# A change to a kernel

A Trainium2 kernel in raw Bass. Each change is traced through the code before it is run; then its result is given, and at the end why.

## The inputs

From the reference program:

~~~python
kernel_name = 'mk_xattn_seq_d1_seqx_r2_d9de99'
~~~

The reference program's inputs, by name, type and shape:

~~~text
x: float32 [16, 512, 1024]
ctx_2048: float32 [16, 512, 1024]
L0_xattn_theta_w: float32 [256, 512]
L0_xattn_theta_b: float32 [256]
L0_xattn_phi_w: float32 [256, 512]
L0_xattn_phi_b: float32 [256]
L0_xattn_g_w: float32 [256, 512]
L0_xattn_g_b: float32 [256]
L0_xattn_w_w: float32 [512, 256]
L0_xattn_w_b: float32 [512]
L0_xattn_bn_gamma: float32 [512]
L0_xattn_bn_beta: float32 [512]
L0_xattn_bn_mean: float32 [512]
L0_xattn_bn_var: float32 [512]
~~~

## The kernel

This version passes the check below.

~~~python
from contextlib import ExitStack
import concourse.bass as bass
from concourse import mybir
F32 = mybir.dt.float32
F32R = mybir.dt.float32r
BF16 = mybir.dt.bfloat16
ALU = mybir.AluOpType
ACT = mybir.ActivationFunctionType
P = 128
EPS = 1e-5
def xattn_kernel(nc, x, ctx_in, theta_w, theta_b, phi_w, phi_b, g_w, g_b, w_w, w_b,
                 bn_gamma, bn_beta, bn_mean, bn_var, out):
    B, C, N = x.shape
    CI = theta_w.shape[0]
    KC = C // P
    KI = CI // P
    HALF = 512
    NH = N // HALF
    CH = N // P
    QT = 4
    QN = N // QT
    NK = C // 32
    RING = 4
    assert CH * 32 == QN and NH * HALF == N
    ROW0 = [sum((KC - r) * P for r in range(i)) for i in range(KC)]
    UPPER = ROW0[-1] + P
    BANK_OF_ROW = [0, 1, 2, 2]
    BANK_SPAN = [(ROW0[0], ROW0[1]), (ROW0[1], ROW0[2]), (ROW0[2], UPPER)]
    LOWER = [(3, 2), (2, 1), (3, 1), (1, 0), (2, 0), (3, 0)]
    T_BANK = [0, 1, 2, 0]
    Q_BANK = [1, 2]
    T_ORDER = [3, 2, 1, 0]
    NW = 5
    SETUP_GROUPS = 10
    G_S, G_LOW, G_TH, G_OUT = 0, 1, 3, 7
    GROUPS = G_OUT + KC * NH
    def seq(b, pos):
        return b * GROUPS + (SETUP_GROUPS + pos)
    with ExitStack() as ctx:
        def sb(name, shape, dt=F32):
            return ctx.enter_context(nc.sbuf_tensor(name, shape, dt))
        def sem(name):
            return ctx.enter_context(nc.semaphore(name))
        x_sb = [sb(f"x_sb{p}", [P, KC, N]) for p in range(2)]
        ctx_sb = sb("ctx_sb", [P, NK, QN])
        ctxT = sb("ctxT", [P, RING, C])
        ctxT_hi = sb("ctxT_hi", [P, CH, C], F32R)
        ctxT_lo = sb("ctxT_lo", [P, CH, C], F32R)
        x_hi = sb("x_hi", [P, KC, N], F32R)
        x_lo = sb("x_lo", [P, KC, N], F32R)
        th_hi = sb("th_hi", [P, KI, N], F32R)
        th_lo = sb("th_lo", [P, KI, N], F32R)
        gram_hi = sb("gram_hi", [P, UPPER], F32R)
        gram_lo = sb("gram_lo", [P, UPPER], F32R)
        low_hi = sb("low_hi", [P, len(LOWER), P], F32R)
        low_lo = sb("low_lo", [P, len(LOWER), P], F32R)
        stage = sb("stage", [P, UPPER])
        t_hi = sb("t_hi", [P, KC, CI], F32R)
        t_lo = sb("t_lo", [P, KC, CI], F32R)
        q_hi = sb("q_hi", [P, KI, C], F32R)
        q_lo = sb("q_lo", [P, KI, C], F32R)
        wt_hi = sb("wt_hi", [P, KC, CI], F32R)
        wt_lo = sb("wt_lo", [P, KC, CI], F32R)
        wp_hi = sb("wp_hi", [P, KC, CI], F32R)
        wp_lo = sb("wp_lo", [P, KC, CI], F32R)
        z_hi = sb("z_hi", [P, KC, C], F32R)
        z_lo = sb("z_lo", [P, KC, C], F32R)
        phi_nat = sb("phi_nat", [P, KI, C])
        zb_row = sb("zb_row", [P, C])
        bp_row = sb("bp_row", [P, CI])
        ctx_sum = sb("ctx_sum", [P, C])
        sum_hi = sb("sum_hi", [P, C], F32R)
        sum_lo = sb("sum_lo", [P, C], F32R)
        ident = sb("ident", [P, P])
        ones_r = sb("ones_r", [P, P], F32R)
        junk = sb("junk", [P, KI, C], BF16)
        s_col = sb("s_col", [P, KC])
        p1_raw = sb("p1_raw", [P, KI])
        p1 = sb("p1", [P, KI])
        vec_rows = sb("vec_rows", [5 * KC + 3 * KI, P])
        vec_cols = sb("vec_cols", [P, 5 * KC + 3 * KI])
        bt_col, bp_col, bg_col = (vec_cols[:, 5 * KC + i * KI:5 * KC + (i + 1) * KI] for i in range(3))
        nbp_col = sb("nbp_col", [P, KI])
        tmp = sb("tmp", [P, 8, KC])
        const = sb("const", [P, KC])
        scale = sb("scale", [P, KC])
        g_nat = x_sb[1][:, 0, :].rearrange("p (k c) -> p k c", k=KI)
        w_nat = x_sb[1][:, 1, :].rearrange("p (m c) -> p m c", m=KC)
        ws_nat = x_sb[1][:, 2, :].rearrange("p (m c) -> p m c", m=KC)
        wsT = x_sb[1][:, 3, :].rearrange("p (k o) -> p k o", k=KI)
        theta_nat = stage[:, 0:KI * C].rearrange("p (k c) -> p k c", k=KI)
        bg_wide = stage[:, KI * C:KI * C + KI * P].rearrange("p (k c) -> p k c", k=KI)
        gbank = [ctx.enter_context(nc.psum_tensor(f"gbank{i}", [P, HALF], F32)) for i in range(3)]
        wbank = [ctx.enter_context(nc.psum_tensor(f"wbank{i}", [P, HALF], F32)) for i in range(NW)]
        def bank(pos):
            return wbank[(SETUP_GROUPS + pos) % NW]
        in_w1, in_w2, in_w3, in_vec, in_bp = (sem(n) for n in ("in_w1", "in_w2", "in_w3", "in_vec", "in_bp"))
        in_w4 = sem("in_w4")
        in_ctx = sem("in_ctx")
        in_x = [sem(f"in_x{p}") for p in range(2)]
        stored = sem("stored")
        ident_done, ones_done = sem("ident_done"), sem("ones_done")
        vec_step = sem("vec_step")
        vec_turned = sem("vec_turned")
        root_done = sem("root_done")
        wide_done = sem("wide_done")
        zb_done, zb_taken = sem("zb_done"), sem("zb_taken")
        split_hi = sem("split_hi")
        ctxT_made = sem("ctxT_made")
        ctxT_hi_made = sem("ctxT_hi_made")
        ctxT_lo_made = sem("ctxT_lo_made")
        ctxT_used = sem("ctxT_used")
        sum_split = sem("sum_split")
        x_hi_made, x_lo_made = sem("x_hi_made"), sem("x_lo_made")
        gram_chunk = sem("gram_chunk")
        gram_row = sem("gram_row")
        gram_f32 = sem("gram_f32")
        gram_hi_made, gram_lo_made = sem("gram_hi_made"), sem("gram_lo_made")
        low_hi_made, low_lo_made = sem("low_hi_made"), sem("low_lo_made")
        s_made = sem("s_made")
        th_hi_made, th_lo_made = sem("th_hi_made"), sem("th_lo_made")
        t_done, t_taken, t_hi_made, t_lo_made = (sem(n) for n in ("t_done", "t_taken", "t_hi_made", "t_lo_made"))
        q_done, q_taken, q_hi_made, q_lo_made = (sem(n) for n in ("q_done", "q_taken", "q_hi_made", "q_lo_made"))
        work_done = sem("work_done")
        work_free = sem("work_free")
        out_made = sem("out_made")
        def f(ap):
            return ap.bitcast(F32)
        def upper(tile, j, i):
            at = ROW0[j] + (i - j) * P
            return tile[:, at:at + P]
        def gram_block(up, low, j, i):
            return upper(up, j, i) if j <= i else low[:, LOWER.index((j, i)), :]
        def batches(eng, body):
            with_pairs = (B - 2) // 2
            with eng.Fori(0, with_pairs) as t:
                body(2 * t, t, 0, True, True)
                body(2 * t + 1, t, 1, True, True)
            body(B - 2, B // 2 - 1, 0, True, False)
            body(B - 1, B // 2 - 1, 1, False, False)
        block = ctx.enter_context(nc.Block())
        @block.sync
        def _(sp):
            def load_ctx(b):
                src = ctx_in[b].rearrange("(k q) (a n) -> a q k n", q=32, a=QT)
                for a in range(QT):
                    sp.dma_start(ctx_sb[32 * a:32 * a + 32, :, :], src[a]).then_inc(in_ctx, 16)
            def load_x(b, par):
                sp.dma_start(x_sb[par][:, :, :], x[b].rearrange("(m p) n -> p m n", p=P)).then_inc(in_x[par], 16)
            sp.dma_start(w_nat, w_w.rearrange("(m p) c -> p m c", p=P)).then_inc(in_w1, 16)
            row = 0
            for v in (w_b, bn_gamma, bn_beta, bn_mean, bn_var, theta_b, phi_b, g_b):
                rows = v.shape[0] // P
                sp.dma_start(vec_rows[row:row + rows, :], v.rearrange("(m p) -> m p", p=P)).then_inc(in_vec, 16)
                row += rows
            sp.dma_start(g_nat, g_w.rearrange("(k p) c -> p k c", p=P)).then_inc(in_w2, 16)
            load_ctx(0)
            sp.dma_start(phi_nat[:, :, :], phi_w.rearrange("(k p) c -> p k c", p=P)).then_inc(in_w3, 16)
            sp.dma_start(theta_nat, theta_w.rearrange("(k p) c -> p k c", p=P)).then_inc(in_w4, 16)
            sp.dma_start(bp_row[:, :], phi_b.partition_broadcast(P)).then_inc(in_bp, 16)
            load_x(0, 0)
            sp.wait_ge(ctxT_made, CH)
            load_ctx(1)
            sp.wait_ge(work_done, SETUP_GROUPS - 4)
            sp.wait_ge(zb_done, 1)
            load_x(1, 1)
            def body(b, half, par, nxt, nxt2):
                if nxt2:
                    sp.wait_ge(ctxT_made, CH * b + 2 * CH)
                    load_ctx(b + 2)
                for m in range(KC):
                    sp.wait_ge(out_made, b * (KC * NH) + NH * (m + 1))
                    sp.dma_start(out[b].rearrange("(m p) n -> m p n", p=P)[m], x_sb[par][:, m, :]).then_inc(stored, 16)
                if nxt2:
                    sp.wait_ge(stored, b * (16 * KC) + 16 * KC)
                    load_x(b + 2, par)
            batches(sp, body)
            sp.wait_ge(stored, 16 * KC * B)
        @block.gpsimd
        def _(pool):
            nc.gpsimd.memset(ident[:, :], 0.0).then_inc(ident_done, 1)
            pool.wait_ge(ident_done, 1)
            nc.gpsimd.affine_select(out=ident[:, :], in_=ident[:, :], compare_op=ALU.not_equal, fill=1.0, base=0,
                                    pattern=[[-1, P]], channel_multiplier=1).then_inc(ident_done, 1)
            nc.gpsimd.memset(ones_r[:, :].bitcast(F32), 1.0).then_inc(ones_done, 1)
            def prep_ctx(b):
                for c in range(CH):
                    src = ctxT[:, c % RING, :]
                    pool.wait_ge(ctxT_hi_made, CH * b + (c + 1))
                    nc.gpsimd.tensor_tensor(ctxT_lo[:, c, :], src, f(ctxT_hi[:, c, :]),
                                            ALU.subtract).then_inc(ctxT_lo_made, 1)
                    if c == 0:
                        nc.gpsimd.tensor_copy(ctx_sum[:, :], src).then_inc(ctxT_used, 1)
                    else:
                        pool.wait_ge(ctxT_used, CH * b + c)
                        if c == CH - 1:
                            nc.gpsimd.tensor_tensor(sum_hi[:, :], ctx_sum[:, :], src, ALU.add).then_inc(sum_split, 1)
                        nc.gpsimd.tensor_tensor(ctx_sum[:, :], ctx_sum[:, :], src, ALU.add).then_inc(ctxT_used, 1)
                pool.wait_ge(ctxT_used, CH * b + CH)
                pool.wait_ge(sum_split, 2 * b + 1)
                nc.gpsimd.tensor_tensor(sum_lo[:, :], ctx_sum[:, :], f(sum_hi[:, :]), ALU.subtract).then_inc(sum_split, 1)
            def prep_x(b, par):
                for k in range(KC):
                    pool.wait_ge(x_hi_made, KC * b + (k + 1))
                    nc.gpsimd.tensor_tensor(x_lo[:, k, :], x_sb[par][:, k, :], f(x_hi[:, k, :]),
                                            ALU.subtract).then_inc(x_lo_made, 1)
            prep_ctx(0)
            prep_x(0, 0)
            def body(b, half, par, nxt, nxt2):
                if nxt:
                    prep_ctx(b + 1)
                    prep_x(b + 1, 1 - par)
            batches(pool, body)
        @block.scalar
        def _(act):
            def hi(dst, src, sem_):
                nc.scalar.activation(dst, src, ACT.Copy).then_inc(sem_, 1)
            def ctx_hi(b, c):
                act.wait_ge(ctxT_made, CH * b + (c + 1))
                hi(ctxT_hi[:, c, :], ctxT[:, c % RING, :], ctxT_hi_made)
            def prep_x(b, half, par):
                act.wait_ge(in_x[par], 16 * half + 16)
                for k in range(KC):
                    hi(x_hi[:, k, :], x_sb[par][:, k, :], x_hi_made)
            act.wait_ge(vec_step, 2)
            nc.scalar.activation(tmp[:, 1, :], tmp[:, 0, :], ACT.Sqrt).then_inc(root_done, 1)
            for c in range(CH):
                ctx_hi(0, c)
            for g in range(KC):
                act.wait_ge(work_done, 3 + g)
                hi(z_hi[:, g, :], wbank[(2 + g) % NW][:, :], split_hi)
            for g, dst in ((6, wp_hi[:, 0:2, :]), (7, wp_hi[:, 2:4, :]), (8, wt_hi[:, 0:2, :]), (9, wt_hi[:, 2:4, :])):
                act.wait_ge(work_done, g + 1)
                hi(dst, wbank[g % NW][:, :].rearrange("p (k c) -> p k c", k=2), split_hi)
            prep_x(0, 0, 0)
            def body(b, half, par, nxt, nxt2):
                if nxt:
                    for c in range(CH - 1):
                        act.wait_ge(gram_chunk, (CH - 1) * b + (c + 1))
                        ctx_hi(b + 1, c)
                for i, (a, z) in enumerate(BANK_SPAN):
                    act.wait_ge(gram_row, 3 * b + (i + 1))
                    hi(stage[:, a:z], gbank[i][:, 0:z - a], gram_f32)
                if nxt:
                    ctx_hi(b + 1, CH - 1)
                for g in range(2):
                    act.wait_ge(work_done, seq(b, G_LOW + g + 1))
                    hi(low_hi[:, 3 * g:3 * g + 3, :],
                       bank(G_LOW + g)[:, 0:3 * P].rearrange("p (j c) -> p j c", j=3), low_hi_made)
                def theta(m):
                    for h in range(NH):
                        act.wait_ge(work_done, seq(b, G_TH + NH * m + h + 1))
                        nc.scalar.activation(th_hi[:, m, h * HALF:(h + 1) * HALF], bank(G_TH + NH * m + h)[:, :],
                                             ACT.Identity, bias=bt_col[:, m:m + 1]).then_inc(th_hi_made, 1)
                theta(0)
                for r, m in enumerate(T_ORDER):
                    act.wait_ge(t_taken, KC * b + (r + 1))
                    hi(t_hi[:, m, :], stage[:, r * CI:(r + 1) * CI], t_hi_made)
                for k in range(KI):
                    act.wait_ge(q_taken, KI * b + (k + 1))
                    hi(q_hi[:, k, :], stage[:, k * C:(k + 1) * C], q_hi_made)
                theta(1)
                if nxt:
                    prep_x(b + 1, half + (1 if par else 0), 1 - par)
            batches(act, body)
        @block.vector
        def _(dve):
            steps = [0]
            def chain(ins):
                steps[0] += 1
                ins.then_inc(vec_step, 1)
                dve.wait_ge(vec_step, steps[0])
            def transpose_chunk(b, c, free):
                if free:
                    dve.wait_ge(ctxT_used, CH * b + (c + 1 - RING))
                nc.vector.transpose(ctxT[:, c % RING, :].rearrange("p (k q) -> p k q", q=32),
                                    ctx_sb[:, :, 32 * c:32 * c + 32]).then_inc(ctxT_made, 1)
            dve.wait_ge(vec_turned, 1)
            chain(nc.vector.tensor_copy(vec_cols[:, :], gbank[1][:, 0:5 * KC + 3 * KI]))
            wb_, gamma_, beta_, mean_, var_ = (vec_cols[:, i * KC:(i + 1) * KC] for i in range(5))
            ve, root, r0, r2, r3, r4, wm = (tmp[:, i, :] for i in range(7))
            chain(nc.vector.tensor_scalar(ve, var_, EPS, None, ALU.add))
            dve.wait_ge(root_done, 1)
            chain(nc.vector.reciprocal(r0, root))
            chain(nc.vector.tensor_tensor(r2, r0, r0, ALU.mult))
            chain(nc.vector.tensor_tensor(r3, r2, ve, ALU.mult))
            chain(nc.vector.tensor_scalar(r4, r3, -0.5, 1.5, ALU.mult, ALU.add))
            chain(nc.vector.tensor_tensor(r2, r0, r4, ALU.mult))
            chain(nc.vector.tensor_tensor(scale[:, :], r2, gamma_, ALU.mult))
            chain(nc.vector.tensor_tensor(wm, wb_, mean_, ALU.subtract))
            chain(nc.vector.tensor_tensor(r3, wm, scale[:, :], ALU.mult))
            chain(nc.vector.tensor_tensor(const[:, :], r3, beta_, ALU.add))
            nc.vector.tensor_scalar(nbp_col[:, :], bp_col[:, :], float(N), None, ALU.mult).then_inc(wide_done, 1)
            dve.wait_ge(in_w1, 16)
            for m in range(KC):
                nc.vector.tensor_scalar(ws_nat[:, m, :], w_nat[:, m, :], scale[:, m:m + 1], 1.0 / N,
                                        ALU.mult, ALU.mult).then_inc(wide_done, 1)
            dve.wait_ge(ones_done, 1)
            for k in range(KI):
                nc.vector.tensor_scalar(bg_wide[:, k, :], f(ones_r[:, :]), bg_col[:, k:k + 1], None,
                                        ALU.mult).then_inc(wide_done, 1)
            for k in range(KI):
                dve.wait_ge(work_done, k + 1)
                nc.vector.tensor_copy(wsT[:, k, :], wbank[k][:, :]).then_inc(work_free, 1)
            dve.wait_ge(in_ctx, 16 * QT)
            for c in range(CH):
                transpose_chunk(0, c, c >= RING)
            for g in range(KC):
                dve.wait_ge(split_hi, g + 1)
                nc.vector.tensor_tensor(z_lo[:, g, :], wbank[(2 + g) % NW][:, :], f(z_hi[:, g, :]),
                                        ALU.subtract).then_inc(work_free, 1)
            dve.wait_ge(zb_done, 1)
            nc.vector.tensor_copy(zb_row[:, :], gbank[0][:, :]).then_inc(zb_taken, 1)
            for g, dh, dl in ((6, wp_hi[:, 0:2, :], wp_lo[:, 0:2, :]), (7, wp_hi[:, 2:4, :], wp_lo[:, 2:4, :]),
                              (8, wt_hi[:, 0:2, :], wt_lo[:, 0:2, :]), (9, wt_hi[:, 2:4, :], wt_lo[:, 2:4, :])):
                dve.wait_ge(split_hi, g - 1)
                nc.vector.tensor_tensor(dl, wbank[g % NW][:, :].rearrange("p (k c) -> p k c", k=2), f(dh),
                                        ALU.subtract).then_inc(work_free, 1)
            dve.wait_ge(in_bp, 16)
            def body(b, half, par, nxt, nxt2):
                dve.wait_ge(work_done, seq(b, G_S + 1))
                s_all = bank(G_S)
                for i in range(KC):
                    nc.vector.tensor_tensor_reduce(junk[:, 0, i * P:(i + 1) * P], s_all[:, i * P:(i + 1) * P], ident[:, :], 1.0, 0.0,
                                                   ALU.mult, ALU.add, s_col[:, i:i + 1]).then_inc(s_made, 1)
                for k in range(KI):
                    if k == 1:
                        dve.wait_ge(s_made, 7 * b + KC)
                    ins = nc.vector.tensor_tensor_reduce(junk[:, 1 - k, :], s_all[:, :], phi_nat[:, k, :], 1.0, 0.0,
                                                         ALU.mult, ALU.add, p1_raw[:, k:k + 1])
                    ins.then_inc(s_made, 1)
                dve.wait_ge(s_made, 7 * b + 6)
                nc.vector.tensor_tensor(p1[:, :], p1_raw[:, :], nbp_col[:, :], ALU.add).then_inc(s_made, 1)
                dve.wait_ge(s_made, 7 * b + 7)
                dve.sem_inc(work_free, 1)
                if nxt:
                    dve.wait_ge(in_ctx, b * (16 * QT) + 32 * QT)
                    for c in range(CH):
                        transpose_chunk(b + 1, c, True)
                for i, (a, z) in enumerate(BANK_SPAN):
                    dve.wait_ge(gram_f32, 3 * b + (i + 1))
                    nc.vector.tensor_copy(gram_hi[:, a:z], stage[:, a:z]).then_inc(gram_hi_made, 1)
                    dve.wait_ge(gram_hi_made, 3 * b + (i + 1))
                    nc.vector.tensor_tensor(gram_lo[:, a:z], stage[:, a:z], f(gram_hi[:, a:z]),
                                            ALU.subtract).then_inc(gram_lo_made, 1)
                for g in range(2):
                    dve.wait_ge(low_hi_made, 2 * b + (g + 1))
                    nc.vector.tensor_tensor(low_lo[:, 3 * g:3 * g + 3, :],
                                            bank(G_LOW + g)[:, 0:3 * P].rearrange("p (j c) -> p j c", j=3),
                                            f(low_hi[:, 3 * g:3 * g + 3, :]),
                                            ALU.subtract).then_inc(low_lo_made, 1)
                    dve.wait_ge(low_lo_made, 2 * b + (g + 1))
                    dve.sem_inc(work_free, 1)
                def theta(m):
                    for h in range(NH):
                        dve.wait_ge(th_hi_made, KI * NH * b + (NH * m + h + 1))
                        cols = slice(h * HALF, (h + 1) * HALF)
                        nc.vector.scalar_tensor_tensor(out=th_lo[:, m, cols], in0=bank(G_TH + NH * m + h)[:, :],
                                                       scalar=bt_col[:, m:m + 1], in1=f(th_hi[:, m, cols]),
                                                       op0=ALU.add, op1=ALU.subtract).then_inc(th_lo_made, 1)
                theta(0)
                def t_lo_part(r):
                    m = T_ORDER[r]
                    dve.wait_ge(t_hi_made, KC * b + (r + 1))
                    nc.vector.tensor_tensor(t_lo[:, m, :], stage[:, r * CI:(r + 1) * CI], f(t_hi[:, m, :]),
                                            ALU.subtract).then_inc(t_lo_made, 1)
                for r, m in enumerate(T_ORDER):
                    dve.wait_ge(t_done, KC * b + (r + 1))
                    nc.vector.scalar_tensor_tensor(out=stage[:, r * CI:(r + 1) * CI], in0=bp_row[:, :],
                                                   scalar=s_col[:, m:m + 1],
                                                   in1=gbank[T_BANK[r]][:, 0:CI],
                                                   op0=ALU.mult, op1=ALU.add).then_inc(t_taken, 1)
                    if r > 0:
                        t_lo_part(r - 1)
                t_lo_part(KC - 1)
                def q_lo_part(k):
                    dve.wait_ge(q_hi_made, KI * b + (k + 1))
                    nc.vector.tensor_tensor(q_lo[:, k, :], stage[:, k * C:(k + 1) * C], f(q_hi[:, k, :]),
                                            ALU.subtract).then_inc(q_lo_made, 1)
                for k in range(KI):
                    dve.wait_ge(q_done, KI * b + (k + 1))
                    nc.vector.scalar_tensor_tensor(out=stage[:, k * C:(k + 1) * C], in0=zb_row[:, :],
                                                   scalar=p1[:, k:k + 1], in1=gbank[Q_BANK[k]][:, :],
                                                   op0=ALU.mult, op1=ALU.add).then_inc(q_taken, 1)
                    if k > 0:
                        q_lo_part(k - 1)
                q_lo_part(KI - 1)
                theta(1)
                dve.wait_ge(th_lo_made, KI * NH * b + KI * NH)
                dve.sem_inc(work_free, KI * NH)
                for m in range(KC):
                    for h in range(NH):
                        pos = G_OUT + NH * m + h
                        cols = slice(h * HALF, (h + 1) * HALF)
                        dve.wait_ge(work_done, seq(b, pos + 1))
                        nc.vector.scalar_tensor_tensor(out=x_sb[par][:, m, cols], in0=bank(pos)[:, :],
                                                       scalar=const[:, m:m + 1], in1=x_sb[par][:, m, cols],
                                                       op0=ALU.add, op1=ALU.add).then_inc(out_made, 1)
                        dve.wait_ge(out_made, b * (KC * NH) + (NH * m + h + 1))
                        dve.sem_inc(work_free, 1)
            batches(dve, body)
        @block.tensor
        def _(pe):
            def mm(dst, lhsT, rhs, start, stop):
                return nc.tensor.matmul(dst, lhsT, rhs, start=start, stop=stop, skip_group_check=True)
            def setup():
                pe.wait_ge(ident_done, 2)
                pe.wait_ge(in_vec, 16 * 8)
                rows = 5 * KC + 3 * KI
                nc.tensor.transpose(gbank[1][:, 0:rows], vec_rows[:, :], ident[0:rows, 0:rows]).then_inc(vec_turned, 1)
                pe.wait_ge(wide_done, 1 + KC)
                for k in range(KI):
                    for m in range(KC):
                        ins = nc.tensor.transpose(wbank[k][:, m * P:(m + 1) * P], ws_nat[:, m, k * P:(k + 1) * P],
                                                  ident[:, :])
                    ins.then_inc(work_done, 1)
                pe.wait_ge(in_w2, 16)
                pe.wait_ge(work_free, KI)
                for j in range(KC):
                    for k in range(KI):
                        ins = nc.tensor.matmul(wbank[(2 + j) % NW][:, :], g_nat[:, k, j * P:(j + 1) * P], wsT[:, k, :],
                                               start=k == 0, stop=k == KI - 1)
                    ins.then_inc(work_done, 1)
                pe.wait_ge(wide_done, 1 + KC + KI)
                for k in range(KI):
                    ins = nc.tensor.matmul(gbank[0][:, :], bg_wide[:, k, :], wsT[:, k, :], start=k == 0,
                                           stop=k == KI - 1)
                ins.then_inc(zb_done, 1)
                for name, nat, first in ((in_w3, phi_nat, 6), (in_w4, theta_nat, 8)):
                    pe.wait_ge(name, 16)
                    for g in range(2):
                        pe.wait_ge(work_free, first + g - NW + 1)
                        for j in range(2):
                            for k in range(KI):
                                c = 2 * g + j
                                ins = nc.tensor.transpose(
                                    wbank[(first + g) % NW][:, j * CI + k * P:j * CI + (k + 1) * P],
                                    nat[:, k, c * P:(c + 1) * P], ident[:, :])
                        ins.then_inc(work_done, 1)
            setup()
            pe.wait_ge(zb_taken, 1)
            def body(b, half, par, nxt, nxt2):
                def own(pos):
                    pe.wait_ge(work_free, seq(b, pos - NW + 1))
                own(G_S)
                pe.wait_ge(sum_split, 2 * b + 2)
                mm(bank(G_S)[:, :], ones_r[:, :], sum_hi[:, :], True, False)
                mm(bank(G_S)[:, :], ones_r[:, :], sum_lo[:, :], False, True).then_inc(work_done, 1)
                for c in range(CH):
                    pe.wait_ge(ctxT_lo_made, CH * b + (c + 1))
                    for i in range(KC):
                        base = 0 if i < 3 else ROW0[3] - ROW0[2]
                        dst = gbank[BANK_OF_ROW[i]][:, base:base + C - i * P]
                        h_i = ctxT_hi[:, c, i * P:(i + 1) * P]
                        l_i = ctxT_lo[:, c, i * P:(i + 1) * P]
                        mm(dst, h_i, ctxT_hi[:, c, i * P:], c == 0 and i < 3, False)
                        mm(dst, h_i, ctxT_lo[:, c, i * P:], False, False)
                        ins = mm(dst, l_i, ctxT_hi[:, c, i * P:], False, c == CH - 1)
                        if c == CH - 1 and i != 2:
                            ins.then_inc(gram_row, 1)
                    if c < CH - 1:
                        ins.then_inc(gram_chunk, 1)
                def theta(m, ks):
                    for k in ks:
                        if k == 0:
                            for h in range(NH):
                                own(G_TH + NH * m + h)
                        if m == 0:
                            pe.wait_ge(x_lo_made, KC * b + (k + 1))
                        w_h, w_l = wt_hi[:, k, m * P:(m + 1) * P], wt_lo[:, k, m * P:(m + 1) * P]
                        for w, src in ((w_h, x_hi), (w_h, x_lo), (w_l, x_hi)):
                            for h in range(NH):
                                last = k == KC - 1 and w is w_l
                                ins = mm(bank(G_TH + NH * m + h)[:, :], w, src[:, k, h * HALF:(h + 1) * HALF],
                                         k == 0 and src is x_hi and w is w_h, last)
                                if last:
                                    ins.then_inc(work_done, 1)
                def t_block(r):
                    m = T_ORDER[r]
                    dst = gbank[T_BANK[r]][:, 0:CI]
                    for j in range(KC):
                        g_h, g_l = gram_block(gram_hi, low_hi, j, m), gram_block(gram_lo, low_lo, j, m)
                        mm(dst, g_h, wp_hi[:, j, :], j == 0, False)
                        mm(dst, g_h, wp_lo[:, j, :], False, False)
                        ins = mm(dst, g_l, wp_hi[:, j, :], False, j == KC - 1)
                    ins.then_inc(t_done, 1)
                theta(0, (0, 1))
                pe.wait_ge(gram_f32, 3 * b + 3)
                for g in range(2):
                    own(G_LOW + g)
                    for n in range(3):
                        j, i = LOWER[3 * g + n]
                        ins = nc.tensor.transpose(bank(G_LOW + g)[:, n * P:(n + 1) * P], upper(stage, i, j), ident[:, :])
                    ins.then_inc(work_done, 1)
                theta(0, (2, 3))
                pe.wait_ge(gram_lo_made, 3 * b + 3)
                t_block(0)
                pe.wait_ge(low_lo_made, 2 * b + 1)
                t_block(1)
                t_block(2)
                pe.wait_ge(low_lo_made, 2 * b + 2)
                pe.wait_ge(t_taken, KC * b + 1)
                t_block(3)
                theta(1, (0, 1))
                pe.wait_ge(t_taken, KC * b + 3)
                for r, j in enumerate(T_ORDER):
                    pe.wait_ge(t_lo_made, KC * b + (r + 1))
                    for k in range(KI):
                        dst = gbank[Q_BANK[k]][:, :]
                        t_h, t_l = t_hi[:, j, k * P:(k + 1) * P], t_lo[:, j, k * P:(k + 1) * P]
                        mm(dst, t_h, z_hi[:, j, :], r == 0, False)
                        mm(dst, t_h, z_lo[:, j, :], False, False)
                        ins = mm(dst, t_l, z_hi[:, j, :], False, r == KC - 1)
                        if r == KC - 1:
                            ins.then_inc(q_done, 1)
                theta(1, (2, 3))
                def out_part(m, k):
                    if k == 0:
                        for h in range(NH):
                            own(G_OUT + NH * m + h)
                    q_h, q_l = q_hi[:, k, m * P:(m + 1) * P], q_lo[:, k, m * P:(m + 1) * P]
                    for w, src in ((q_h, th_hi), (q_h, th_lo), (q_l, th_hi)):
                        for h in range(NH):
                            last = k == KI - 1 and w is q_l
                            ins = mm(bank(G_OUT + NH * m + h)[:, :], w, src[:, k, h * HALF:(h + 1) * HALF],
                                     k == 0 and src is th_hi and w is q_h, last)
                            if last:
                                ins.then_inc(work_done, 1)
                pe.wait_ge(q_lo_made, KI * b + 1)
                out_part(0, 0)
                out_part(1, 0)
                pe.wait_ge(q_lo_made, KI * b + 2)
                pe.wait_ge(th_lo_made, KI * NH * b + KI * NH)
                out_part(0, 1)
                out_part(1, 1)
                for m in (2, 3):
                    out_part(m, 0)
                    out_part(m, 1)
            batches(pe, body)
_INS = ['x', 'ctx_2048', 'L0_xattn_theta_w', 'L0_xattn_theta_b', 'L0_xattn_phi_w', 'L0_xattn_phi_b',
        'L0_xattn_g_w', 'L0_xattn_g_b', 'L0_xattn_w_w', 'L0_xattn_w_b', 'L0_xattn_bn_gamma',
        'L0_xattn_bn_beta', 'L0_xattn_bn_mean', 'L0_xattn_bn_var']
_OUT = ((16, 512, 1024), 'float32')
def kernel(**inputs):
    import numpy as _np
    import concourse.bacc as _bacc
    from concourse import mybir as _mybir
    from concourse.bass_utils import run_bass_kernel_spmd as _run
    nc = _bacc.Bacc("TRN2", target_bir_lowering=False, num_devices=1, dynamic_dma_scratch_size=1024)
    arrays, args = {}, []
    for name in _INS:
        a = _np.ascontiguousarray(inputs[name])
        arrays[f"in_{name}_dram"] = a
        args.append(nc.dram_tensor(f"in_{name}_dram", a.shape, _mybir.dt.from_np(a.dtype), kind="ExternalInput").ap())
    shape, dtype = _OUT
    args.append(nc.dram_tensor("out_0_dram", shape, _mybir.dt.from_np(_np.dtype(dtype)), kind="ExternalOutput").ap())
    xattn_kernel(nc, *args)
    r = _run(nc, [arrays], core_ids=[0])
    return r.results[0]["out_0_dram"]
~~~

## The check

Each version is built for the chip and then run in the instruction-level simulator with its race detector on. The run must end, and the outputs must be finite and agree with the reference within bounds. A version can fail by a data race, a semaphore race, a deadlock, NaN or inf, wrong values, a read of memory that it has not written, or a refusal by the build. The simulator fills memory that was never written with NaN and refuses most reads of bytes that still belong to an earlier tile.

## Change 1, to the kernel above

~~~diff
--- before.py
+++ after.py
@@ -21,6 +21,7 @@
     QN = N // QT
     NK = C // 32
     RING = 4
+    EARLY = 6
     assert CH * 32 == QN and NH * HALF == N
     ROW0 = [sum((KC - r) * P for r in range(i)) for i in range(KC)]
     UPPER = ROW0[-1] + P
@@ -116,14 +117,13 @@
         gram_row = sem("gram_row")
         gram_f32 = sem("gram_f32")
         gram_hi_made, gram_lo_made = sem("gram_hi_made"), sem("gram_lo_made")
-        low_hi_made, low_lo_made = sem("low_hi_made"), sem("low_lo_made")
+        low_hi_made = sem("low_hi_made")
         s_made = sem("s_made")
-        th_hi_made, th_lo_made = sem("th_hi_made"), sem("th_lo_made")
+        th_hi_made = sem("th_hi_made")
         t_done, t_taken, t_hi_made, t_lo_made = (sem(n) for n in ("t_done", "t_taken", "t_hi_made", "t_lo_made"))
         q_done, q_taken, q_hi_made, q_lo_made = (sem(n) for n in ("q_done", "q_taken", "q_hi_made", "q_lo_made"))
         work_done = sem("work_done")
         work_free = sem("work_free")
-        out_made = sem("out_made")
         def f(ap):
             return ap.bitcast(F32)
         def upper(tile, j, i):
@@ -169,7 +169,7 @@
                     sp.wait_ge(ctxT_made, CH * b + 2 * CH)
                     load_ctx(b + 2)
                 for m in range(KC):
-                    sp.wait_ge(out_made, b * (KC * NH) + NH * (m + 1))
+                    sp.wait_ge(work_free, seq(b, G_OUT + NH * (m + 1)))
                     sp.dma_start(out[b].rearrange("(m p) n -> m p n", p=P)[m], x_sb[par][:, m, :]).then_inc(stored, 16)
                 if nxt2:
                     sp.wait_ge(stored, b * (16 * KC) + 16 * KC)
@@ -183,12 +183,15 @@
             nc.gpsimd.affine_select(out=ident[:, :], in_=ident[:, :], compare_op=ALU.not_equal, fill=1.0, base=0,
                                     pattern=[[-1, P]], channel_multiplier=1).then_inc(ident_done, 1)
             nc.gpsimd.memset(ones_r[:, :].bitcast(F32), 1.0).then_inc(ones_done, 1)
-            def prep_ctx(b):
+            def prep_ctx(b, first=False):
                 for c in range(CH):
                     src = ctxT[:, c % RING, :]
-                    pool.wait_ge(ctxT_hi_made, CH * b + (c + 1))
-                    nc.gpsimd.tensor_tensor(ctxT_lo[:, c, :], src, f(ctxT_hi[:, c, :]),
-                                            ALU.subtract).then_inc(ctxT_lo_made, 1)
+                    if first:
+                        pool.wait_ge(ctxT_made, c + 1)
+                    else:
+                        pool.wait_ge(ctxT_hi_made, CH * b + (c + 1))
+                        nc.gpsimd.tensor_tensor(ctxT_lo[:, c, :], src, f(ctxT_hi[:, c, :]),
+                                                ALU.subtract).then_inc(ctxT_lo_made, 1)
                     if c == 0:
                         nc.gpsimd.tensor_copy(ctx_sum[:, :], src).then_inc(ctxT_used, 1)
                     else:
@@ -204,7 +207,7 @@
                     pool.wait_ge(x_hi_made, KC * b + (k + 1))
                     nc.gpsimd.tensor_tensor(x_lo[:, k, :], x_sb[par][:, k, :], f(x_hi[:, k, :]),
                                             ALU.subtract).then_inc(x_lo_made, 1)
-            prep_ctx(0)
+            prep_ctx(0, first=True)
             prep_x(0, 0)
             def body(b, half, par, nxt, nxt2):
                 if nxt:
@@ -235,14 +238,12 @@
             prep_x(0, 0, 0)
             def body(b, half, par, nxt, nxt2):
                 if nxt:
-                    for c in range(CH - 1):
+                    for c in range(EARLY):
                         act.wait_ge(gram_chunk, (CH - 1) * b + (c + 1))
                         ctx_hi(b + 1, c)
                 for i, (a, z) in enumerate(BANK_SPAN):
                     act.wait_ge(gram_row, 3 * b + (i + 1))
                     hi(stage[:, a:z], gbank[i][:, 0:z - a], gram_f32)
-                if nxt:
-                    ctx_hi(b + 1, CH - 1)
                 for g in range(2):
                     act.wait_ge(work_done, seq(b, G_LOW + g + 1))
                     hi(low_hi[:, 3 * g:3 * g + 3, :],
@@ -253,6 +254,9 @@
                         nc.scalar.activation(th_hi[:, m, h * HALF:(h + 1) * HALF], bank(G_TH + NH * m + h)[:, :],
                                              ACT.Identity, bias=bt_col[:, m:m + 1]).then_inc(th_hi_made, 1)
                 theta(0)
+                if nxt:
+                    for c in range(EARLY, CH):
+                        ctx_hi(b + 1, c)
                 for r, m in enumerate(T_ORDER):
                     act.wait_ge(t_taken, KC * b + (r + 1))
                     hi(t_hi[:, m, :], stage[:, r * CI:(r + 1) * CI], t_hi_made)
@@ -303,8 +307,15 @@
                 dve.wait_ge(work_done, k + 1)
                 nc.vector.tensor_copy(wsT[:, k, :], wbank[k][:, :]).then_inc(work_free, 1)
             dve.wait_ge(in_ctx, 16 * QT)
+            def first_lo(c):
+                dve.wait_ge(ctxT_hi_made, c + 1)
+                nc.vector.tensor_tensor(ctxT_lo[:, c, :], ctxT[:, c % RING, :], f(ctxT_hi[:, c, :]),
+                                        ALU.subtract).then_inc(ctxT_lo_made, 1)
             for c in range(CH):
                 transpose_chunk(0, c, c >= RING)
+                if c > 0:
+                    first_lo(c - 1)
+            first_lo(CH - 1)
             for g in range(KC):
                 dve.wait_ge(split_hi, g + 1)
                 nc.vector.tensor_tensor(z_lo[:, g, :], wbank[(2 + g) % NW][:, :], f(z_hi[:, g, :]),
@@ -318,6 +329,10 @@
                                         ALU.subtract).then_inc(work_free, 1)
             dve.wait_ge(in_bp, 16)
             def body(b, half, par, nxt, nxt2):
+                if nxt:
+                    dve.wait_ge(in_ctx, b * (16 * QT) + 32 * QT)
+                    for c in range(EARLY):
+                        transpose_chunk(b + 1, c, True)
                 dve.wait_ge(work_done, seq(b, G_S + 1))
                 s_all = bank(G_S)
                 for i in range(KC):
@@ -325,18 +340,12 @@
                                                    ALU.mult, ALU.add, s_col[:, i:i + 1]).then_inc(s_made, 1)
                 for k in range(KI):
                     if k == 1:
-                        dve.wait_ge(s_made, 7 * b + KC)
+                        dve.wait_ge(s_made, 6 * b + KC)
                     ins = nc.vector.tensor_tensor_reduce(junk[:, 1 - k, :], s_all[:, :], phi_nat[:, k, :], 1.0, 0.0,
                                                          ALU.mult, ALU.add, p1_raw[:, k:k + 1])
                     ins.then_inc(s_made, 1)
-                dve.wait_ge(s_made, 7 * b + 6)
-                nc.vector.tensor_tensor(p1[:, :], p1_raw[:, :], nbp_col[:, :], ALU.add).then_inc(s_made, 1)
-                dve.wait_ge(s_made, 7 * b + 7)
-                dve.sem_inc(work_free, 1)
-                if nxt:
-                    dve.wait_ge(in_ctx, b * (16 * QT) + 32 * QT)
-                    for c in range(CH):
-                        transpose_chunk(b + 1, c, True)
+                dve.wait_ge(s_made, 6 * b + 6)
+                nc.vector.tensor_tensor(p1[:, :], p1_raw[:, :], nbp_col[:, :], ALU.add).then_inc(work_free, 1)
                 for i, (a, z) in enumerate(BANK_SPAN):
                     dve.wait_ge(gram_f32, 3 * b + (i + 1))
                     nc.vector.tensor_copy(gram_hi[:, a:z], stage[:, a:z]).then_inc(gram_hi_made, 1)
@@ -348,17 +357,18 @@
                     nc.vector.tensor_tensor(low_lo[:, 3 * g:3 * g + 3, :],
                                             bank(G_LOW + g)[:, 0:3 * P].rearrange("p (j c) -> p j c", j=3),
                                             f(low_hi[:, 3 * g:3 * g + 3, :]),
-                                            ALU.subtract).then_inc(low_lo_made, 1)
-                    dve.wait_ge(low_lo_made, 2 * b + (g + 1))
-                    dve.sem_inc(work_free, 1)
+                                            ALU.subtract).then_inc(work_free, 1)
                 def theta(m):
                     for h in range(NH):
                         dve.wait_ge(th_hi_made, KI * NH * b + (NH * m + h + 1))
                         cols = slice(h * HALF, (h + 1) * HALF)
                         nc.vector.scalar_tensor_tensor(out=th_lo[:, m, cols], in0=bank(G_TH + NH * m + h)[:, :],
                                                        scalar=bt_col[:, m:m + 1], in1=f(th_hi[:, m, cols]),
-                                                       op0=ALU.add, op1=ALU.subtract).then_inc(th_lo_made, 1)
+                                                       op0=ALU.add, op1=ALU.subtract).then_inc(work_free, 1)
                 theta(0)
+                if nxt:
+                    for c in range(EARLY, CH):
+                        transpose_chunk(b + 1, c, True)
                 def t_lo_part(r):
                     m = T_ORDER[r]
                     dve.wait_ge(t_hi_made, KC * b + (r + 1))
@@ -377,6 +387,7 @@
                     dve.wait_ge(q_hi_made, KI * b + (k + 1))
                     nc.vector.tensor_tensor(q_lo[:, k, :], stage[:, k * C:(k + 1) * C], f(q_hi[:, k, :]),
                                             ALU.subtract).then_inc(q_lo_made, 1)
+                dve.wait_ge(work_free, seq(b, G_S + 1))
                 for k in range(KI):
                     dve.wait_ge(q_done, KI * b + (k + 1))
                     nc.vector.scalar_tensor_tensor(out=stage[:, k * C:(k + 1) * C], in0=zb_row[:, :],
@@ -386,8 +397,6 @@
                         q_lo_part(k - 1)
                 q_lo_part(KI - 1)
                 theta(1)
-                dve.wait_ge(th_lo_made, KI * NH * b + KI * NH)
-                dve.sem_inc(work_free, KI * NH)
                 for m in range(KC):
                     for h in range(NH):
                         pos = G_OUT + NH * m + h
@@ -395,9 +404,7 @@
                         dve.wait_ge(work_done, seq(b, pos + 1))
                         nc.vector.scalar_tensor_tensor(out=x_sb[par][:, m, cols], in0=bank(pos)[:, :],
                                                        scalar=const[:, m:m + 1], in1=x_sb[par][:, m, cols],
-                                                       op0=ALU.add, op1=ALU.add).then_inc(out_made, 1)
-                        dve.wait_ge(out_made, b * (KC * NH) + (NH * m + h + 1))
-                        dve.sem_inc(work_free, 1)
+                                                       op0=ALU.add, op1=ALU.add).then_inc(work_free, 1)
             batches(dve, body)
         @block.tensor
         def _(pe):
@@ -442,10 +449,6 @@
             def body(b, half, par, nxt, nxt2):
                 def own(pos):
                     pe.wait_ge(work_free, seq(b, pos - NW + 1))
-                own(G_S)
-                pe.wait_ge(sum_split, 2 * b + 2)
-                mm(bank(G_S)[:, :], ones_r[:, :], sum_hi[:, :], True, False)
-                mm(bank(G_S)[:, :], ones_r[:, :], sum_lo[:, :], False, True).then_inc(work_done, 1)
                 for c in range(CH):
                     pe.wait_ge(ctxT_lo_made, CH * b + (c + 1))
                     for i in range(KC):
@@ -460,6 +463,11 @@
                             ins.then_inc(gram_row, 1)
                     if c < CH - 1:
                         ins.then_inc(gram_chunk, 1)
+                    if c == CH - 3:
+                        own(G_S)
+                        pe.wait_ge(sum_split, 2 * b + 2)
+                        mm(bank(G_S)[:, :], ones_r[:, :], sum_hi[:, :], True, False)
+                        mm(bank(G_S)[:, :], ones_r[:, :], sum_lo[:, :], False, True).then_inc(work_done, 1)
                 def theta(m, ks):
                     for k in ks:
                         if k == 0:
@@ -495,10 +503,10 @@
                 theta(0, (2, 3))
                 pe.wait_ge(gram_lo_made, 3 * b + 3)
                 t_block(0)
-                pe.wait_ge(low_lo_made, 2 * b + 1)
+                pe.wait_ge(work_free, seq(b, G_LOW + 1))
                 t_block(1)
                 t_block(2)
-                pe.wait_ge(low_lo_made, 2 * b + 2)
+                pe.wait_ge(work_free, seq(b, G_LOW + 2))
                 pe.wait_ge(t_taken, KC * b + 1)
                 t_block(3)
                 theta(1, (0, 1))
@@ -530,7 +538,7 @@
                 out_part(0, 0)
                 out_part(1, 0)
                 pe.wait_ge(q_lo_made, KI * b + 2)
-                pe.wait_ge(th_lo_made, KI * NH * b + KI * NH)
+                pe.wait_ge(work_free, seq(b, G_TH + KI * NH))
                 out_part(0, 1)
                 out_part(1, 1)
                 for m in (2, 3):
~~~

### Trace

1. Hunks, in order.
- `EARLY = 6` is added.
- Semaphores `low_lo_made`, `th_lo_made` and `out_made` are removed.
- The SP store now waits on `work_free >= seq(b, G_OUT + NH*(m+1))`.
- Pool `prep_ctx(0, first=True)` waits on `ctxT_made` and no longer writes `ctxT_lo` for batch 0.
- ACT: `ctx_hi(b+1, c)` for c 0..5 runs early; c 6, 7 run after `theta(0)`.
- DVE setup: `first_lo` writes `ctxT_lo` for batch 0.
- DVE body: transposes 0..5 of b+1 move to the top and 6, 7 after `theta(0)`; `s_made` counts 6 per batch; p1, low_lo, th_lo and out increment `work_free` directly; a new self-wait precedes the q loop.
- PE: the G_S matmuls move inside the gram loop at `c == CH - 3`; three waits move to `work_free`.

2. Constants. C=512, N=1024, so KC=4, NH=2, CH=8, RING=4, QN=256. `CI = theta_w.shape[0]` = 256 gives KI=2. GROUPS = 7+8 = 15, and seq(b,pos) = 15b+10+pos. `gram_chunk` gets 7 increments per batch.

3. `work_free` count. Setup gives 2 (wsT) + 4 (z_lo) + 4 = 10. Each batch gives p1 1, low 2, theta(0) 2, theta(1) 2, out 8, which is 15 and equals GROUPS. All increments come from DVE, in position order 0, 1-2, 3-4, 5-6, 7-14.
- PE `seq(b, G_LOW+1)` = 15b+12 is p1 plus low g=0; 15b+13 adds g=1.
- `seq(b, G_TH+4)` = 15b+17 follows all four th_lo writes.
- SP m=0 waits for 15b+19, positions 7 and 8; m=3 waits for 15b+25, the last out write.
- `own(G_TH+2)` needs 15b+11, the p1 increment. p1 waits `s_made >= 6b+6`, so all six reads of `bank(G_S)` are complete before reuse.
The thresholds all match their producers.

4. `s_made`: 4+2 increments per batch. The waits 6b+4 and 6b+6 agree. The read of `p1` as a scalar is covered by `dve.wait_ge(work_free, seq(b, G_S + 1))`.

5. Setup for batch 0: does the ring progress? DVE `transpose_chunk(0, 4, True)` needs `ctxT_used >= 1`. Pool c=0 needs only `ctxT_made >= 1`, then copies and increments. `first_lo(c-1)` needs `ctxT_hi_made >= c`, and ACT needs only `ctxT_made`. No cycle arises here.

6. Ring overwrite in setup. Before the change `ctxT_used` implied ACT's read of the slot, since Pool waited on `ctxT_hi_made`. Now it does not. Is ACT's read of slot 0 ordered before transpose 4? DVE passes `dve.wait_ge(ctxT_hi_made, 1)` in `first_lo(0)`, issued after transpose 1 and before transpose 4, which closes it. In general `first_lo(c-4)` precedes transpose c.
The read of slot 0 by `first_lo(0)` and the write by transpose 4 are both on DVE, with no wait on `ctxT_lo_made` between them. The Trainium skill, page "PSUM — Partial Sum Buffer", states that the VectorE queue is strict FIFO, and several DVE instructions lie between the two. Whether the detector flags this same-engine write-after-read the Trainium skill does not say. It stands as a possible race.

7. Ring overwrite at the top of DVE body 0. `transpose_chunk(1, c, True)` waits `ctxT_used >= 8 + c - 3`. c=0 needs 5, and slot 0 last held chunk 4. ACT's read of chunk 4 is ordered by `first_lo(4)`, and every `first_lo` precedes the body. c=3 needs 8, which Pool reaches in `prep_ctx(0)`. `in_ctx >= 128` needs `load_ctx(1)`, issued after `ctxT_made >= 8`. Transposes 0..3 can proceed.

8. DVE body 0, c=4 and 5. c=4 needs `ctxT_used >= 9`, Pool's c=0 of `prep_ctx(1)`. Pool first runs `prep_x(0, 0)`, fed by ACT's setup, then waits `ctxT_hi_made >= 9`. ACT waits `gram_chunk >= 1` and `ctxT_made >= 9`. PE's gram chunk 0 of batch 0 needs `zb_taken` and `ctxT_lo_made >= 1`, both given by DVE setup. c=5 needs `ctxT_used >= 10`, through `gram_chunk >= 2`. Both are reachable.

9. PE batch 0 at c=5. `own(G_S)` needs `work_free >= 6`, met in setup. `sum_split >= 2` comes from the end of `prep_ctx(0)`. The two matmuls read `sum_hi` and `sum_lo`, with `work_done` reaching 11. Progress holds for b=0.

10. Does Pool overwrite `sum_hi` for batch 1 before PE has read it? Pool writes it at c=7 after `ctxT_hi_made >= 16`. ACT's `ctx_hi(1, 7)` now follows `act.wait_ge(gram_row, ...)` and `theta(0)` with `work_done >= seq(0, 5)` = 15, which is past the G_S increment at 11. Ordered. The same waits cover the overwrite of `ctxT_hi[:, 6:8]`: `gram_row >= 3b+3` marks the last gram matmul.

11. `ctxT_lo` overwrite, c 0..5 of b+1: Pool follows `ctxT_hi_made`, which follows `gram_chunk >= 7b+c+1`. For c=5 that increment sits on the last gram matmul of chunk 5, issued before the G_S pair. PE's reads of that chunk are finished.

12. Late transposes, DVE after `theta(0)`. b=0, c=6 needs `ctxT_used >= 11` (chunk 2 of batch 1), c=7 needs 12. Pool reaches these from ACT's early copies, which need only `gram_chunk >= 4` and transposes 0..3. ACT then runs `ctx_hi(1, 6)`, waiting `ctxT_made >= 15`. DVE's `theta(0)` needs `th_hi_made` 1 and 2, which ACT issues before that wait. The chain resolves. ACT then moves on to `t_taken`, which DVE gives after the transposes.

13. Batch 1 and the middle trip b=7. PE gram chunk c needs `ctxT_lo_made >= 8b+c+1`. Batch 0's eight increments come from DVE, later ones from Pool. Can a Pool increment fill a batch-0 wait? Pool's first needs `ctxT_hi_made >= 9`, hence `ctxT_made >= 9`, from the transpose issued after `first_lo(7)` on DVE; in FIFO order all eight DVE increments precede it. PE at c=5 needs `sum_split >= 2b+2`: Pool finishes `prep_ctx(b)` during body b-1, after step 12's copies. Pool's `prep_x(b)` follows, needing ACT's `prep_x` at the end of its body b-1. DVE top of body 7: c=0 needs `ctxT_used >= 61`, met by `prep_ctx(7)` reaching 64. `in_ctx >= 64*9` needs `load_ctx(8)` in SP body 6, after `ctxT_made >= 64`, made in DVE body 6. SP body 6 starts once body 5's stores pass `work_free >= 100`. No cycle.

14. `ctx_sb` reload: `ctxT_made >= CH*b + 2*CH` still counts all eight transposes, including the late pair. Slot reuse for b≥1: Pool's `ctxT_used` follows `ctxT_hi_made` and its own `ctxT_lo` read on the same partitions.

15. Bank of G_S in PE body b: `own(G_S)` needs 15b+6, the out write at position 10 of b-1, the same bank modulo 5. It is distinct from the gbank group being accumulated, so `start=True` clears no gram bits. Last trip b=15: `nxt` is false, no transposes, final `work_free` is 250, matching SP's 15·15+25.

16. `junk` and `s_col` across batches: the removed `s_made` wait is replaced by the q-loop self-wait on `work_free`, which follows p1 and thus all six reduces. `first_lo` writes F32R from DVE with both inputs at partition 0, legal in form.

17. Weighing. No certain fault is found: counts agree and no wait cycle appears. The riskiest new access is the setup overwrite of a `ctxT` slot by `transpose_chunk(0, c, True)`. ACT's read is closed by `dve.wait_ge(ctxT_hi_made, c + 1)` in `first_lo`; DVE's own read rests on queue order, leaving a possible race report. The forecast is a pass.

Verdict before the run: it passes the check (chance of passing: 62 in 100).

### Result

The version failed with a data race.

~~~text
RaceCondition: Single-core race (core 0)
WRITE(ctx_sum) without proper synchronization with prior op READ(ctx_sum) which is Pool instruction #18, but this WRITE is only synchronized with Pool instructions through #17.
Prior Instruction I-274 :  PL TensorTensor wait:S[sum_split]>=1 out=[dt.float32r@sum_lo_set:[[512, 128], [1, 512]]] in=[dt.float32@ctx_sum_set:[[512, 128], [1, 512]], dt.float32@sum_hi_set:[[512, 128], [1, 512]]] op=AluOpType.subtract  update:S[sum_split]++1
Current Instruction I-298 :  PL TensorCopy out=[dt.float32@ctx_sum_set:[[512, 128], [1, 512]]] in=[dt.float32@ctxT_set:[[2048, 128], [1, 512]]]  update:S[ctxT_used]++1
~~~

## Trying a fix

The message sets Pool's `tensor_copy` into `ctx_sum` (I-298) against Pool's earlier `sum_lo` subtract (I-274, #18), which reads `ctx_sum`. Synchronization reaches only #17, likely the last `ctx_sum` add, covered by `ctxT_used >= 8`. No Pool wait counts the subtract's own increment, `sum_split` 2. Formerly PE waited for `sum_split >= 2*b + 2` before gram chunk 0, so `gram_chunk`, ACT's `ctxT_hi_made` and Pool's next wait carried that order. The change moved the G_S pair and its wait behind chunk 5, after the `gram_chunk` increments that release the early copies. Pool must wait for `sum_split >= 2*b` before the copy that opens batch `b`. Waiting there keeps the moved matmuls. Later writes of `sum_hi` and `sum_lo` remain ordered through `work_done`.

~~~diff
--- before.py
+++ after.py
@@ -194,4 +194,6 @@
                                                 ALU.subtract).then_inc(ctxT_lo_made, 1)
                     if c == 0:
+                        if not first:
+                            pool.wait_ge(sum_split, 2 * b)
                         nc.gpsimd.tensor_copy(ctx_sum[:, :], src).then_inc(ctxT_used, 1)
                     else:
~~~

For batch 1 the wait needs count 2, and for batch 15 count 30; each is the preceding batch's completed subtract. Pool alone increments `sum_split` and has already issued those instructions, so no cycle or changed count follows. The setup's DVE overwrites of `ctxT` come before the reported write without a report. The remaining risk is a fault hidden in later batches, such as one in the direct `work_free` increments, but their counts match. Chance of passing: 85 in 100.

The patched version passed the check.

The run confirms that the wait removes the reported race and adds no deadlock; the patched version was not run on a chip. It cures the fault, and its wait in front of the `ctxT_hi_made` wait at `c == 0` would serve too. "No Pool wait counts" is too wide: at batch 1 `pool.wait_ge(sum_split, 2 * b + 1)` does, after the copy.

## Why change 1 failed

The rule for these two Pool instructions comes from the message: the overwrite must be synchronized with the earlier read; issue order does not count. A second chain also gave that order before: DVE's transposes of b+1 followed `work_done >= seq(b, G_S + 1)`. The change cut it too. Likely only the checker objects: the Trainium skill, "GPSIMD Engine Reference", has each core finish its share before the next instruction, and both operands start at partition 0.

The trace in hindsight. No step visited `ctx_sum`. Step 1 wrote "the G_S matmuls move inside the gram loop" and did not list `pe.wait_ge(sum_split, 2 * b + 2)` as a moved wait. Steps 8 and 9 tested the chain through `gram_chunk` and `sum_split` only for progress. Step 10 checked `sum_hi` and `ctxT_hi[:, 6:8]`, but not Pool's own reuse of its accumulator. Asking what `ctxT_hi_made >= 9` still implied would have shown `gram_chunk >= 1` and `ctxT_used >= 5`, neither of which follows the `sum_lo` subtract.

Step 6 called the DVE slot overwrite a possible race, and step 17 ranked it as riskiest and forecast a pass, which was wrong. The patched version keeps those lines and passes. They are likely closed by a chain: `first_lo(2)` waits `ctxT_hi_made >= 3`, which follows transpose 2, issued after `first_lo(0)`, and it precedes transpose 4. The recounts of `work_free` in step 3 and of `s_made` in step 4 hold.

To carry over. When a wait moves later in one engine's stream, or work moves above a wait, list what every downstream increment used to imply. Recheck each buffer reused across batches against that list, including a read and an overwrite on the same engine.
